# A change to a kernel

A Trainium2 kernel in raw Bass. Each change is traced through the code before it is run; then its result is given, and at the end why.

## The inputs

From the reference program:

~~~python
kernel_name = 'mk_perceiver_d2_seqx_r2_d7f2dc'
~~~

The reference program's inputs, by name, type and shape:

~~~text
x: float32 [1, 512, 512]
ctx_1024: float32 [1, 8192, 512]
mask_S2_ik0: int32 [8192]
L0_xattn_qkv_w: float32 [1536, 512]
L0_xattn_proj_w: float32 [512, 512]
L0_xattn_proj_b: float32 [512]
L0_attn_sin: float32 [2048, 32]
L0_attn_cos: float32 [2048, 32]
L0_attn_decay: float32 [16, 2, 1]
L0_attn_Wq: float32 [512, 512]
L0_attn_Wv: float32 [512, 512]
L0_attn_Wo: float32 [512, 512]
L0_attn_Wg: float32 [512, 512]
L0_attn_ln_g: float32 [512]
L0_attn_ln_b: float32 [512]
L0_ffn_w_gate: float32 [1536, 512]
L0_ffn_w_up: float32 [1536, 512]
L0_ffn_w_down: float32 [512, 1536]
L1_xattn_Wq: float32 [512, 512]
L1_xattn_Wkv: float32 [64, 512]
L1_xattn_Wc: float32 [512, 512]
L1_attn_W_in: float32 [2320, 512]
L1_attn_conv_w: float32 [1280, 4]
L1_attn_conv_b: float32 [1280]
L1_attn_dt_bias: float32 [16]
L1_attn_A_log: float32 [16]
L1_attn_D: float32 [16]
L1_attn_norm_w: float32 [1024]
L1_attn_W_out: float32 [512, 1024]
L1_ffn_w1: float32 [2048, 512]
L1_ffn_conv_w: float32 [2048, 1, 3]
L1_ffn_conv_b: float32 [2048]
L1_ffn_w2: float32 [512, 2048]
~~~

## The kernel

This version passes the check below. Parts that the changes do not touch are left out, as marked.

~~~python
from contextlib import ExitStack
import concourse.bass as bass
from concourse import mybir
F32 = mybir.dt.float32
F16 = mybir.dt.float16
BF16 = mybir.dt.bfloat16
I32 = mybir.dt.int32
U32 = mybir.dt.uint32
ALU = mybir.AluOpType
ACT = mybir.ActivationFunctionType
AX = mybir.AxisListType
RMAX = bass.bass_isa.ReduceOp.max
RADD = bass.bass_isa.ReduceOp.add
P = 128
D = 512
DT = D // P
N = 512
NT = N // P
M = 8192
MT = M // P
CH = 4
NCH = MT // CH
PAIRS = NCH // 2
EPS = 1e-5
ROUND = 12582912.0
FF0 = 1536
F0T = FF0 // P
QB = 32
ATT_H = 16
DH = D // ATT_H
SSM_H = 16
SSM_P = 64
SSM_I = SSM_H * SSM_P
SSM_N = 128
CONV = SSM_I + 2 * SSM_N
CVT = CONV // P
IT = SSM_I // P
PROJ = 2 * SSM_I + 2 * SSM_N + SSM_H
FF1 = 2048
F1T = FF1 // P
QP = PROJ // 4
W_UP = 64.0
NEG = -1e30
Q_SCALE = float(D // 8) ** -0.5
def layout(v, np):
    def arr(name):
        return np.asarray(v[name])
    def blocks32(w):
        o, i = w.shape
        return w.reshape(o // QB, QB, i // P, P // QB, QB).transpose(3, 1, 2, 0, 4).reshape(P, (i // P) * o)
    def columns(x):
        return x.reshape(-1, P).T
# ... lines 53 to 56 left out
    out = {
# ... lines 58 to 70 left out
        "Wk1T": np.tile(wkv[:DH].T, (1, P // DH)), "Wv1T": np.tile(wkv[DH:].T, (1, P // DH)),
# ... lines 72 to 82 left out
def perceiver_kernel(nc, a, out):
    ctx = ExitStack()
    with ctx:
        def sb(name, shape, dt):
            return ctx.enter_context(nc.sbuf_tensor(name, shape, dt))
        def sem(name):
            return ctx.enter_context(nc.semaphore(name))
        X = sb("X", [P, NT, D], F32)
        XN = sb("XN", [P, NT, D], F32)
        XT = sb("XT", [P, DT, N], F32)
        IDENT = sb("IDENT", [P, P], F32)
        ONES = sb("ONES", [P, P], F32)
        MEANW = sb("MEANW", [P, P], F32)
        UPPER = sb("UPPER", [P, P], F32)
        IDENTB = sb("IDENTB", [P, P], BF16)
        FUTUREB = sb("FUTUREB", [P, P], BF16)
        ZROW = sb("ZROW", [1, D], F16)
        MASKI = sb("MASKI", [P, MT], I32)
        MASK = sb("MASK", [P, MT], F32)
        W_RECIP = sb("W_RECIP", [P, 8], F32)
        W_MEAN = sb("W_MEAN", [P, 2], F32)
        MASKC = sb("MASKC", [P, 2, CH], F32)
        EPSC = sb("EPSC", [P, 1], F32)
        STATS = sb("STATS", [P, NT, 6], F32)
        MV = sb("MV", [P, NT, 2], F32)
        STD = sb("STD", [P, NT], F32)
        RSTD = sb("RSTD", [P, NT], F32)
        COLS = sb("COLS", [P, 64], F32)
        SM = sb("SM", [P, 64], F32)
        arena = sb("arena", [P, 178 * 256], F32)
        PS = ctx.enter_context(nc.psum_tensor("PS", [P, 8, 512], F32))
# ... lines 114 to 126 left out
        K = 1024
        def marks(*names):
            return {name: n + 1 for n, name in enumerate(names)}
        PE_MARK = marks("s0_close", "s0_den", "s1_mean", "s1_var", "s4_dt_psum", "s4_sums", "s5_row_psum", "s5_mag_psum", "s5_scale_psum")
        DVE_MARK = marks("s0_mask", "s1_rstd", "w_scale", "s3_memidx", "s4_dtb", "s4_dta", "s4_sums_read", "s4_la", "s5_xinv", "s5_row", "s5_scale",
                          "s5_out_scale")
        ACT_MARK = marks("s1_std", "s3_mks_hi", "s4_softplus", "s4_ela", "s4_rms")
        POOL_MARK = marks("s0_primed", "const_ready", "s1_wall", "s3_primed", "s3_iota", "s3_ones", "s4_pad", "s4_wout", "s5_pad")
# ... lines 135 to 137 left out
        pool_marks = sem("pool_marks")
# ... lines 139 to 156 left out
        def settle(eng):
            eng.sem_inc(settled, 1)
        def norm_tile(dve, stage, t):
            n = NT * stage + t + 1
            dve.bn_stats(STATS[:, t, :], X[:, t, :]).then_inc(ln_stats, 1)
            dve.wait_ge(ln_stats, n)
            dve.bn_aggr(MV[:, t, :], STATS[:, t, :]).then_inc(ln_var, 1)
            dve.wait_ge(ln_std, n)
            dve.reciprocal(RSTD[:, t:t + 1], STD[:, t:t + 1]).then_inc(ln_rstd, 1)
            dve.wait_ge(ln_rstd, n)
            return dve.tensor_scalar(XN[:, t, :], X[:, t, :], MV[:, t, 0:1], RSTD[:, t:t + 1],
                                     ALU.subtract, ALU.mult)
        def norm_act(act, stage):
            for t in range(NT):
                act.wait_ge(ln_var, NT * stage + t + 1)
                act.activation(STD[:, t:t + 1], MV[:, t, 1:2], ACT.Sqrt, bias=EPSC[:, 0:1]).then_inc(ln_std, 1)
        def add_tile(dve, stage, t, scale=None):
            dve.wait_ge(out_psum, NT * stage + t + 1)
            if scale is None:
                ins = dve.tensor_tensor(X[:, t, :], PS[:, 4 + t, :], X[:, t, :], ALU.add)
            else:
                ins = dve.scalar_tensor_tensor(out=X[:, t, :], in0=PS[:, 4 + t, :], scalar=scale, in1=X[:, t, :],
                                               op0=ALU.mult, op1=ALU.add)
            ins.then_inc(x_done, 1)
            dve.wait_ge(x_done, NT * stage + t + 1)
        def turn_tile(pe, stage, t):
            pe.wait_ge(ln_xn, NT * stage + t + 1)
            for c in range(DT):
                ins = pe.transpose(PS[:, c, t * P:(t + 1) * P], XN[:, t, c * P:(c + 1) * P], IDENT[:, :])
                if t == NT - 1:
                    ins.then_inc(xt_psum, 1)
        def keep_warm(pe, bank, rounds):
            with pe.Fori(0, rounds):
                for _ in range(8):
                    pe.matmul(PS[:, bank, 0:P], IDENT[:, :], ONES[:, :], start=True, stop=True)
        def matmul_split(pe, out, weights, moving, c, n):
            (w_hi, w_lo), (m_hi, m_lo) = weights, moving
            pe.matmul(out, w_hi, m_hi, start=(c == 0), stop=False)
            pe.matmul(out, w_hi, m_lo, start=False, stop=False)
            return pe.matmul(out, w_lo, m_hi, start=False, stop=(c == n - 1))
        def transpose_x_act(act, stage):
            for c in range(DT):
                act.wait_ge(xt_psum, DT * stage + c + 1)
                act.copy(XT[:, c, :], PS[:, c, :]).then_inc(xt_ready, 1)
        class Order:
            def __init__(self, eng, s):
                self.eng, self.s, self.n = eng, s, 0
            def __call__(self, ins):
                self.n += 1
                ins.then_inc(self.s, 1)
                self.eng.wait_ge(self.s, self.n)
            def note(self, ins):
                self.n += 1
                ins.then_inc(self.s, 1)
            def wait(self):
                self.eng.wait_ge(self.s, self.n)
        XT_HI = XT[:, 0:2, :].rearrange("p a b -> p (a b)").bitcast(F16).rearrange("p (c n) -> p c n", c=DT)
        XT_LO = XT[:, 2:4, :].rearrange("p a b -> p (a b)").bitcast(F16).rearrange("p (c n) -> p c n", c=DT)
        def split_x_act(act, stage):
            for c in range(DT):
                act.wait_ge(xt_psum, DT * stage + c + 1)
                act.copy(XT_HI[:, c, :], PS[:, c, :]).then_inc(xt_hi, 1)
        def split_x_dve(dve, before):
            for c in range(DT):
                dve.wait_ge(xt_hi, DT * before + c + 1)
                dve.tensor_tensor(XT_LO[:, c, :], PS[:, c, :], XT_HI[:, c, :], ALU.subtract).then_inc(xt_ready, 1)
        ST = view(0, [MT, N])
        CR = view(128 * K, [2, CH, 512])
        CHI = view(144 * K, [2, CH, 512], F16)
        CLO = view(152 * K, [2, CH, 512], F16)
        QHI = view(160 * K, [DT, N], F16)
        QLO = view(164 * K, [DT, N], F16)
        PHI = view(160 * K, [CH, N], F16)
        PLO = view(172 * K, [CH, N], F16)
        PSUMS = view(164 * K, [N])
        RUNMAX = view(168 * K, [N])
        COLMAX = view(170 * K, [N])
        WQ = view(0, [DT, D])
        WK = view(8 * K, [DT, D])
        WQK = view(16 * K, [DT, D])
        PROJT = XN
        WVT = XT
        O = view(0, [NT, D])
        Z = view(8 * K, [DT, D])
        BIAS = view(16 * K, [D])
# ... lines 242 to 268 left out
        BANKS = 8
        AHEAD_SPLIT = 2
        AHEAD_TILES = CH + 1
        AHEAD_BANK = BANKS
# ... lines 273 to 505 left out
        RW = view(18 * K, [4, DT, D])
        STATE = view(50 * K, [DT, N])
        SQ = STATE
        Y = view(58 * K, [DT, N])
        GATE = view(66 * K, [DT, N])
        RSTDB = view(74 * K, [N])
        WABS = view(0, [2, 2048])
        LAM, LNG, LNB = SM[:, 0:DT], SM[:, DT:2 * DT], SM[:, 2 * DT:3 * DT]
# ... lines 514 to 521 left out
        def s1_loads(sp):
            for n, name in enumerate(("WvT", "WqT", "WgT", "WoT")):
                sp.dma_start(RW[:, n], a[name].rearrange("(t p) c -> p t c", p=P)).then_inc(w_in[1], 16)
            for dst, name in ((LAM, "lam"), (LNG, "lng"), (LNB, "lnb")):
                sp.dma_start(dst, a[name]).then_inc(w_in[1], 16)
        def s1_pool(pool, link):
            scale_pieces(pool, 0, 9)
            pool.wait_ge(s1_abs, 8)
            pool.partition_all_reduce(COLS[:, 56:64], COLS[:, 48:56], P, RADD).then_inc(pool_marks, 1)
# ... lines 531 to 618 left out
        UP = view(0, [F0T, N])
        GT = view(24 * K, [F0T, N])
        SG = view(48 * K, [F0T, N])
        PIECE = FF0
        PIECES = 3 * F0T * D // PIECE
        FRAW = view(76 * K, [4, PIECE])
        NBLK = PIECE // QB
        BSC = view(100 * K, [PIECES, NBLK])
        BRC = view(102 * K + 512, [PIECES, NBLK])
        SPLIT = 8
        FW_HI = view(106 * K, [SPLIT, PIECE], F16)
        FW_LO = view(130 * K, [SPLIT, PIECE], F16)
        FWP = view(154 * K, [PIECES - SPLIT, PIECE])
        GU_HI = view(106 * K, [2, DT, FF0], F16)
        GU_LO = view(130 * K, [2, DT, FF0], F16)
        DNW = view(154 * K, [F0T, D])
        TILE_MAG = SM[:, 40:64].rearrange("p (a b) -> p a b", a=2)
        SLICES = 3
        PER = F0T // SLICES
        AM = COLS[:, 8:13]
        AR = COLS[:, 16:21]
        SC = COLS[:, 24:29]
        RC = COLS[:, 32:37]
# ... lines 642 to 663 left out
        def s2_loads(sp):
            for p in range(PIECES):
                if p >= 4:
                    sp.wait_ge(s2_w, p - 3)
                sp.dma_start(FRAW[:, p % 4, :], a["ffnB"][p]).then_inc(s2_raw[p % 4], 16)
# ... lines 669 to 688 left out
        def piece_low(pool, p):
            pool.wait_ge(s2_w_hi, p + 1)
            pool.tensor_tensor(FW_LO[:, p, :], FWP[:, p % 2, :], FW_HI[:, p, :], ALU.subtract).then_inc(s2_w_lo, 1)
        def scale_pieces(pool, start, end):
            for p in range(start, end):
                w = FRAW[:, p % 4, :].rearrange("p (k s) -> p k s", s=QB)
                pool.wait_ge(s2_brc, p + 1)
                pool.tensor_tensor(w, w, BRC[:, p, :].unsqueeze(2).to_broadcast([P, NBLK, QB]),
                                   ALU.mult).then_inc(s2_scaled, 1)
                if 3 <= p < SPLIT + 3:
                    piece_low(pool, p - 3)
        def add_round(act, p):
            act.wait_ge(s2_scaled, p + 1)
            act.activation(FRAW[:, p % 4, :], FRAW[:, p % 4, :], ACT.Copy, bias=ROUND).then_inc(s2_rounded, 1)
            if 2 <= p < SPLIT + 2:
                act.wait_ge(s2_w, p - 1)
                act.activation(FW_HI[:, p - 2, :], FWP[:, p % 2, :], ACT.Copy).then_inc(s2_w_hi, 1)
        def tiles(v, k):
            return v[:, k * PER:(k + 1) * PER, :]
        def s2_pool(pool, link):
            for n in range(4):
                if n == 1:
                    scale_pieces(pool, 9, PIECES)
                pool.wait_ge(s2_mag, n + 1)
                pool.partition_all_reduce(AR[:, n:n + 1], AM[:, n:n + 1], P, RMAX).then_inc(s2_all, 1)
            pool.wait_ge(s2_scale, 4)
            for k in range(SLICES):
                link(pool.tensor_scalar(tiles(UP, k), tiles(UP, k), RC[:, 3:4], ROUND, ALU.mult, ALU.add))
                pool.tensor_scalar(tiles(UP, k), tiles(UP, k), -ROUND, SC[:, 3:4], ALU.add, ALU.mult).then_inc(s2_up_q, 1)
            pool.wait_ge(s2_mag, 5)
            pool.partition_all_reduce(AR[:, 4:5], AM[:, 4:5], P, RMAX).then_inc(s2_all, 1)
        def take_up(act, start, end):
            for g in range(start, end):
                act.wait_ge(s2_up_psum, g + 1)
                act.activation(UP[:, g, :], PS[:, (F0T + g) % 8, :], ACT.Copy, scale=1.0 / W_UP).then_inc(s2_up, 1)
# ... lines 724 to 750 left out
        def s2_dve(dve, link):
            def scale_of(n, last=None):
                dve.wait_ge(s2_all, n + 1)
                if last is not None:
                    link(dve.tensor_scalar(AR[:, n:n + 1], AR[:, n:n + 1], SC[:, last:last + 1], None, ALU.mult))
                link(dve.tensor_scalar(SC[:, n:n + 1], AR[:, n:n + 1], 1.0 / 32767.0, 1e-12, ALU.mult, ALU.max))
                if last is None:
                    dve.reciprocal(RC[:, n:n + 1], SC[:, n:n + 1]).then_inc(s2_scale, 1)
                else:
                    link(dve.reciprocal(RC[:, n:n + 1], SC[:, n:n + 1]))
                    dve.tensor_scalar(RC[:, n:n + 1], RC[:, n:n + 1], SC[:, last:last + 1], None,
                                      ALU.mult).then_inc(s2_scale, 1)
                dve.wait_ge(s2_scale, n + 1)
            dve.wait_ge(s2_tmag, NT)
            dve.tensor_reduce(AM[:, 0:1], TILE_MAG[:, 0, 0:NT], AX.X, ALU.max).then_inc(s2_mag, 1)
            scale_of(0)
            link(dve.tensor_scalar(XN[:, :, :], XN[:, :, :], RC[:, 0:1], ROUND, ALU.mult, ALU.add))
            for t in range(NT):
                dve.tensor_scalar(XN[:, t, :], XN[:, t, :], ROUND, SC[:, 0:1], ALU.subtract, ALU.mult).then_inc(ln_xn, 1)
            split_x_dve(dve, 0)
            def tile_magnitude(n, v, g, copied):
                dve.wait_ge(copied, g + 1)
                dve.tensor_reduce(TILE_MAG[:, n, g:g + 1], v[:, g, :], AX.X, ALU.max,
                                  apply_absolute_value=True).then_inc(s2_tmag, 1)
# ... lines 775 to 778 left out
            dve.wait_ge(s2_tmag, NT + F0T)
            dve.tensor_reduce(AM[:, 1:2], TILE_MAG[:, 0, :], AX.X, ALU.max).then_inc(s2_mag, 1)
            scale_of(1)
            for k in range(SLICES):
# ... lines 783 to 797 left out
            dve.wait_ge(s2_tmag, NT + F0T + 8 + SLICES)
            dve.tensor_reduce(AM[:, 2:3], TILE_MAG[:, 0, 0:SLICES], AX.X, ALU.max).then_inc(s2_mag, 1)
            scale_of(2)
            for g in range(8, F0T):
                tile_magnitude(1, UP, g, s2_up)
            dve.wait_ge(s2_tmag, NT + 2 * F0T + SLICES)
            dve.tensor_reduce(AM[:, 3:4], TILE_MAG[:, 1, :], AX.X, ALU.max).then_inc(s2_mag, 1)
            scale_of(3)
            for k in range(SLICES):
# ... lines 807 to 812 left out
            dve.wait_ge(s2_tmag, NT + 2 * F0T + 2 * SLICES)
            dve.tensor_reduce(AM[:, 4:5], TILE_MAG[:, 1, 0:SLICES], AX.X, ALU.max).then_inc(s2_mag, 1)
            scale_of(4, last=2)
            for k in range(SLICES):
# ... lines 817 to 851 left out
        W12B = view(53 * K, [8, 2048], BF16)
        WQ1 = view(86 * K, [DT, D])
        WK1 = view(94 * K, [DT, P])
        WV1 = view(96 * K, [DT, P])
# ... lines 856 to 859 left out
        QHI3 = view(138 * K, [DT, N], F16)
        QLO3 = view(142 * K, [DT, N], F16)
        QST = view(37 * K, [ATT_H, N], F16)
        SHIFT = view(146 * K, [DT, 2, N], F16)
        TRAW = view(154 * K, [2048])
        TMID = view(162 * K, [2048])
        TOP8 = view(170 * K, [2, NT, 8])
        IDX8 = view(171 * K, [2, NT, 8], U32)
        TOPV = view(172 * K, [NCH, NT])
        TOPI = view(172 * K + 512, [NCH, NT])
        FROM_END = view(173 * K, [NCH, NT], I32)
        FROM_ENDF = view(173 * K + 512, [NCH, NT])
        BEST = view(174 * K, [NT])
        MEMIDX = view(174 * K + 64, [NT], U32)
        NMAX = view(174 * K + 512, [DT, NT, 4])
        MEM = view(154 * K, [NT, D])
        MEMT = view(162 * K, [DT, N])
        MKS = view(170 * K, [N], F16)
        MVAL = view(171 * K, [NT, DH])
        PT = view(106 * K, [16, N])
        ATTT = view(138 * K, [DT, N])
        DEN = view(154 * K, [N])
        WINH = view(0, [4 * DT, QP], F16)
        WINL = view(18 * K + 512, [4 * DT, QP], F16)
        WINRAW = [XN[:, 2 * b:2 * b + 2, :].rearrange("p a b -> p (a b)")[:, 0:QP] for b in range(2)]
        UNITS = NT * ATT_H
        GROUPS = DT
        PAIRS_G = 2 * NT
        ENTRIES = GROUPS * (PAIRS_G + 1)
        MSHIFT = 64.0
        LAG = 4
        s3_clip = sem("s3_clip")
        s3_whole = sem("s3_whole")
        s3_tern = sem("s3_tern")
# ... lines 894 to 897 left out
        s3_piece = sem("s3_piece")
        s3_q_psum = sem("s3_q_psum")
        s3_q_hi = sem("s3_q_hi")
        s3_q_lo = sem("s3_q_lo")
        s3_qst = sem("s3_qst")
# ... lines 903 to 905 left out
        s3_scores = sem("s3_scores")
        s3_max = sem("s3_max")
        s3_idx = sem("s3_idx")
# ... lines 909 to 911 left out
        s3_kv_psum = sem("s3_kv_psum")
        s3_kv = sem("s3_kv")
        s3_entry = sem("s3_entry")
        s3_taken = [sem("s3_taken_even"), sem("s3_taken_odd")]
        s3_row_hi = sem("s3_row_hi")
        s3_logits = sem("s3_logits")
        s3_p = sem("s3_p")
        s3_pv = sem("s3_pv")
        s3_den = sem("s3_den")
        s3_attt = sem("s3_attt")
        def s3_sp(sp):
            sp.wait_ge(s2_w, PIECES)
            sp.dma_start(WQ1, a["Wq1T"].rearrange("(t p) c -> p t c", p=P)).then_inc(w_in[3], 16)
            sp.dma_start(WK1, a["Wk1T"].rearrange("(t p) c -> p t c", p=P)).then_inc(w_in[3], 16)
            sp.dma_start(WV1, a["Wv1T"].rearrange("(t p) c -> p t c", p=P)).then_inc(w_in[3], 16)
            sp.dma_start(WC1, a["Wc1T"].rearrange("(t p) c -> p t c", p=P)).then_inc(w_in[3], 16)
            sp.wait_ge(pool_marks, POOL_MARK["s3_primed"])
            sp.wait_ge(s2_up_psum, F0T)
            with sp.Fori(0, PAIRS) as i:
# ... lines 931 to 935 left out
                for b in range(2):
                    sp.wait_ge(s3_win_lo, i * 2 + b + 1)
                    sp.dma_start(WINRAW[b], a["WinT"][i * 2 + b]).then_inc(s3_win[b], 16)
                sp.wait_ge(s3_clip, i + 1)
                sp.dma_start(TRAW, a["w12"][i]).then_inc(s3_piece, 16)
            for g in range(GROUPS):
                e = shift_entry(g)
                sp.wait_ge(s3_taken[e % 2], e // 2 + 1)
                for r in range(2):
                    sp.dma_start(QST[96 + r:97 + r, 4 * g:4 * g + 4, :], SHIFT[0:4, g, r, :]).then_inc(s3_qst, 16)
            sp.wait_ge(s3_logits, UNITS)
            s4_loads(sp)
        def shift_entry(g):
            return g * (PAIRS_G + 1) + PAIRS_G
        def s3_pool(pool, link):
# ... lines 951 to 958 left out
            with pool.Fori(0, PAIRS) as i:
                for b in range(2):
                    c = i * 2 + b
                    pool.wait_ge(s3_chunk[b], i * 16 + 16)
                    pool.wait_ge(s3_scores, c * CH + 1)
                    settle(pool)
                    pool.tensor_scalar(CHI3[:, b], CR3[:, b], 1.0, 0.0, ALU.mult, ALU.add).then_inc(s3_hi, 1)
                    pool.wait_ge(s3_hi, c + 1 + AHEAD_SPLIT)
                    pool.tensor_tensor(CLO3[:, b], CR3[:, b], CHI3[:, b], ALU.subtract).then_inc(s3_lo, 1)
                    pool.wait_ge(s3_win_hi, c + 1)
                    pool.tensor_tensor(WINL[:, c, :], WINRAW[b], WINH[:, c, :], ALU.subtract).then_inc(s3_win_lo, 1)
            pool.wait_ge(x_done, NT * 3)
            pool.iota(FROM_END, pattern=[[-CH * P, NCH], [0, NT]], base=M, channel_multiplier=0).then_inc(pool_marks, 1)
            pool.wait_ge(s3_tern, 8)
            pool.wait_ge(pool_marks, POOL_MARK["s3_iota"])
            pool.memset(MKS[96:98, :], MSHIFT).then_inc(pool_marks, 1)
            pool.wait_ge(dve_marks, DVE_MARK["s3_memidx"])
            for t in range(NT):
                pool.indirect_dma_start(out=MEM[:, t, :], out_offset=None, in_=a["ctx"],
                                        in_offset=bass.IndirectOffsetOnAxis(ap=MEMIDX[:, t:t + 1], axis=0)
                                        ).then_inc(s3_mem, 16)
        def s3_act(act, link):
            transpose_x_act(act, 3)
            for e in range(DT):
                act.wait_ge(s3_q_psum, e + 1)
                act.copy(QHI3[:, e, :], PS[:, 4 + e, :]).then_inc(s3_q_hi, 1)
            act.wait_ge(s3_q_hi, DT)
            act.wait_ge(s3_q_lo, DT)
            stacked = QST.rearrange("p (g j) n -> p j g n", j=4)
            for r, part in enumerate((QHI3, QLO3, QHI3)):
                for j in range(4):
                    act.dma_start(stacked[r * DH:(r + 1) * DH, j], part[j * DH:(j + 1) * DH, :, :]).then_inc(s3_qst, 16)
            with act.Fori(0, PAIRS) as i:
                for b in range(2):
                    c = i * 2 + b
                    act.wait_ge(s3_win[b], i * 16 + 16)
                    act.activation(WINRAW[b], WINRAW[b], ACT.Copy, scale=W_UP).then_inc(s3_win_up, 1)
                    act.wait_ge(s3_win_up, c + 1)
                    act.activation(WINH[:, c, :], WINRAW[b], ACT.Copy).then_inc(s3_win_hi, 1)
            for c in range(DT):
                act.wait_ge(s3_memt_psum, c + 1)
                act.copy(MEMT[:, c, :], PS[:, c, :]).then_inc(s3_memt, 1)
            act.wait_ge(s3_kv_psum, 1)
            act.activation(MKS[0:96, :], PS[0:96, 4, :], ACT.Copy, scale=float(DH) ** -0.5).then_inc(act_marks, 1)
            def shift_hi(g):
                e = shift_entry(g)
                act.wait_ge(s3_entry, e + 1)
                act.activation(SHIFT[0:4, g, 0, :], PS[0:4, 2 * (e % 2), :], ACT.Copy,
                               scale=1.0 / MSHIFT).then_inc(s3_row_hi, 1)
            shift_hi(0)
            for n in range(UNITS):
                act.wait_ge(s3_logits, n + 1)
                if n >= 16:
                    act.wait_ge(s3_pv, n // 4 - 3)
                act.activation(PT[:, n % 16, :], PS[:, 4 + n % 2, :], ACT.Exp).then_inc(s3_p, 1)
                if n % 16 == 10 and n // 16 < GROUPS - 1:
                    shift_hi(n // 16 + 1)
            norm_act(act, 4)
        def s3_dve(dve, link):
            for e in range(DT):
                dve.wait_ge(s3_q_hi, e + 1)
                dve.tensor_tensor(QLO3[:, e, :], PS[:, 4 + e, :], QHI3[:, e, :], ALU.subtract).then_inc(s3_q_lo, 1)
            with dve.Fori(0, PAIRS) as i:
                for b in range(2):
                    c = i * 2 + b
                    for t in range(NT):
                        dve.wait_ge(s3_scores, c * CH + t + 1 + AHEAD_TILES)
                        settle(dve)
                        dve.max(TOP8[:, b, t, :], PS[:, b * CH + t, :]).then_inc(s3_max, 1)
                    for t in range(NT):
                        dve.wait_ge(s3_max, c * CH + t + 1)
                        settle(dve)
                        dve.max_index(IDX8[:, b, t, :], TOP8[:, b, t, :], PS[:, b * CH + t, :]).then_inc(s3_idx, 1)
                    dve.tensor_copy(TOPV[:, c, :], TOP8[:, b, :, 0])
                    dve.wait_ge(s3_idx, c * CH + CH + AHEAD_BANK)
                    dve.tensor_copy(TOPI[:, c, :], IDX8[:, b, :, 0])
                dve.wait_ge(s3_piece, i * 16 + 16)
                dve.tensor_scalar(TMID, TRAW, W_RECIP[:, bass.ds(i, 1)], 1.0, ALU.mult, ALU.min).then_inc(s3_clip, 1)
                dve.wait_ge(s3_clip, i + 2)
                dve.tensor_scalar(TMID, TMID, -1.0, ROUND, ALU.max, ALU.add).then_inc(s3_whole, 1)
                dve.wait_ge(s3_whole, i + 1)
                dve.tensor_scalar(W12B[:, i, :], TMID, ROUND, None, ALU.subtract).then_inc(s3_tern, 1)
            dve.wait_ge(pool_marks, POOL_MARK["s3_iota"])
            link(dve.tensor_copy(FROM_ENDF, FROM_END))
            link(dve.tensor_reduce(BEST, TOPV.rearrange("p c t -> p t c"), AX.X, ALU.max))
            link(dve.tensor_tensor(TOPI, FROM_ENDF, TOPI, ALU.subtract))
            link(dve.tensor_tensor(TOPV, TOPV, BEST.unsqueeze(1).to_broadcast([P, NCH, NT]), ALU.is_equal))
            link(dve.tensor_tensor(TOPI, TOPI, TOPV, ALU.mult))
            link(dve.tensor_reduce(BEST, TOPI.rearrange("p c t -> p t c"), AX.X, ALU.max))
            dve.tensor_scalar(MEMIDX, BEST, -1.0, float(M), ALU.mult, ALU.add).then_inc(dve_marks, 1)
            dve.wait_ge(s3_kv_psum, 2)
            dve.wait_ge(act_marks, ACT_MARK["s3_mks_hi"])
            dve.scalar_tensor_tensor(out=MKS[64:96, :], in0=PS[64:96, 4, :], scalar=float(DH) ** -0.5,
                                     in1=MKS[64:96, :], op0=ALU.mult, op1=ALU.subtract).then_inc(s3_kv, 1)
            dve.tensor_copy(MVAL, PS[:, 5, 0:NT * DH].rearrange("p (a b) -> p a b", a=NT)).then_inc(s3_kv, 1)
            def take_max(e):
                g, i = e // (PAIRS_G + 1), e % (PAIRS_G + 1)
                dve.wait_ge(s3_entry, e + 1)
                bank = 2 * (e % 2)
                dve.tensor_reduce(NMAX[:, g, i // 2, 2 * (i % 2):2 * (i % 2) + 2], PS[:, bank:bank + 2, :], AX.X, ALU.max,
                                  negate=True).then_inc(s3_taken[e % 2], 1)
            def shift_lo(g):
                e = shift_entry(g)
                dve.wait_ge(s3_row_hi, g + 1)
                dve.scalar_tensor_tensor(out=SHIFT[0:4, g, 1, :], in0=PS[0:4, 2 * (e % 2), :], scalar=1.0 / MSHIFT,
                                         in1=SHIFT[0:4, g, 0, :], op0=ALU.mult, op1=ALU.subtract
                                         ).then_inc(s3_taken[e % 2], 1)
            def weighted(g):
                dve.wait_ge(s3_pv, 4 * g + 4)
                dve.reciprocal(DEN, PS[:, 7, :]).then_inc(s3_den, 1)
                dve.wait_ge(s3_den, g + 1)
                dve.tensor_tensor(ATTT[:, g, :], PS[:, 6, :], DEN, ALU.mult).then_inc(s3_attt, 1)
            for e in range(ENTRIES):
                g, i = e // (PAIRS_G + 1), e % (PAIRS_G + 1)
                if i < PAIRS_G:
                    take_max(e)
                    if g and i == 0:
                        shift_lo(g - 1)
                    if g >= 2 and i == 5:
                        weighted(g - 2)
            shift_lo(GROUPS - 1)
            for g in range(GROUPS - 2, GROUPS):
# ... lines 1081 to 1084 left out
        def s3_pe(pe):
            pe.wait_ge(w_in[3], 64)
            for e in range(DT):
# ... lines 1088 to 1092 left out
                ins.then_inc(s3_q_psum, 1)
            pe.wait_ge(s3_q_lo, DT)
            with pe.Fori(0, PAIRS) as i:
                for b in range(2):
# ... lines 1097 to 1099 left out
                    for t in range(NT):
                        pe.wait_ge(s3_idx, c * CH + t + 1)
                        bank = PS[:, b * CH + t, :]
                        cols = slice(t * P, (t + 1) * P)
                        for e in range(DT):
                            pe.matmul(bank, QHI3[:, e, cols], CHI3[:, b, e, :], start=(e == 0), stop=False)
                            pe.matmul(bank, QHI3[:, e, cols], CLO3[:, b, e, :], start=False, stop=False)
                            ins = pe.matmul(bank, QLO3[:, e, cols], CHI3[:, b, e, :], start=False,
                                            stop=(e == DT - 1))
                        ins.then_inc(s3_scores, 1)
            pe.wait_ge(s3_idx, MT + AHEAD_BANK)
            keep_warm(pe, 7, 6)
            pe.wait_ge(s3_mem, 16 * NT)
# ... lines 1113 to 1117 left out
            for c in range(DT):
                ins = pe.matmul(PS[:, 4, :], WK1[:, c, :], MEMT[:, c, :], start=(c == 0), stop=(c == DT - 1))
            ins.then_inc(s3_kv_psum, 1)
            for t in range(NT):
                for c in range(DT):
                    ins = pe.matmul(PS[:, 5, t * DH:(t + 1) * DH], MEMT[:, c, t * P:(t + 1) * P], WV1[:, c, 0:DH],
                                    start=(c == 0), stop=(c == DT - 1))
            ins.then_inc(s3_kv_psum, 1)
            pe.wait_ge(s3_kv, 2)
            pe.wait_ge(s3_qst, 12 * 16)
            pe.wait_ge(pool_marks, POOL_MARK["s3_ones"])
            def entry(e):
                g, i = e // (PAIRS_G + 1), e % (PAIRS_G + 1)
                bank = 2 * (e % 2)
                if e >= 2:
                    pe.wait_ge(s3_taken[e % 2], e // 2)
                if i < PAIRS_G:
                    t, pair = i // 2, i % 2
                    for k in range(2):
                        h = 4 * g + 2 * pair + k
                        ins = pe.matmul(PS[:, bank + k, :], QST[0:96, h, t * P:(t + 1) * P], MKS[0:96, :],
                                        start=True, stop=True)
                else:
                    pe.wait_ge(s3_taken[(e - 1) % 2], (e - 1) // 2 + 1)
                    for t in range(NT):
                        ins = pe.matmul(PS[0:4, bank, t * P:(t + 1) * P], NMAX[:, g, t, :], IDENT[:, :],
                                        start=True, stop=True)
                ins.then_inc(s3_entry, 1)
            def shifted(n):
                g, m, j = n // 16, (n // 4) % 4, n % 4
                if n % 16 == 0:
                    pe.wait_ge(s3_qst, 12 * 16 + 32 * (g + 1))
                if n >= 2:
                    pe.wait_ge(s3_p, n - 1)
                pe.matmul(PS[:, 4 + n % 2, :], MKS[0:98, m * P:(m + 1) * P], QST[0:98, 4 * g + j, :],
                          start=True, stop=True).then_inc(s3_logits, 1)
            def weigh(b):
                g, m = b // 4, b % 4
                pe.wait_ge(s3_p, 4 * b + 4)
                if m == 0 and g:
                    pe.wait_ge(s3_attt, g)
                for bank in (6, 7):
                    for j in range(4):
                        left = MVAL[:, m, :] if bank == 6 else ONES[:, 0:DH]
                        ins = pe.matmul(PS[DH * j:DH * (j + 1), bank, :], left, PT[:, (4 * b + j) % 16, :],
                                        start=(m == 0), stop=(m == NT - 1))
                ins.then_inc(s3_pv, 1)
            first = PAIRS_G + 1 + 4
            steps = (0, 2, 4, 6, 9, 10, 12, 14, 15)
            for e in range(first):
                entry(e)
            for n in range(UNITS + LAG):
                if n < UNITS:
                    shifted(n)
                    if n % 16 in steps:
                        e = first + 9 * (n // 16) + steps.index(n % 16)
                        if e < ENTRIES:
                            entry(e)
                if n >= LAG and (n - LAG) % 4 == 3:
                    weigh((n - LAG) // 4)
            pe.wait_ge(s3_attt, DT)
            for t in range(NT):
                for c in range(DT):
# ... lines 1181 to 1186 left out
        WIN_HI = view(0, [DT, PROJ], F16)
        WIN_LO = view(18 * K + 512, [DT, PROJ], F16)
        WOUT = view(37 * K, [IT, D])
        XBC = view(85 * K, [CVT, N + 3])
        CV = view(106 * K, [CVT, N])
        ZG = view(127 * K, [NT, SSM_I])
        YS = view(143 * K, [NT, SSM_I])
        DTX = view(85 * K, [SSM_I + SSM_P])
        WDTX = view(90 * K, [SSM_I])
        DECAY = view(94 * K, [SSM_H, P])
        BNAT = view(163 * K, [P])
        HS = view(102 * K, [SSM_I])
        TMP = view(159 * K, [SSM_I])
        YT_HI = view(106 * K, [IT, N], F16)
        YT_LO = view(114 * K, [IT, N], F16)
        WOUT_HI = view(0, [IT, D], F16)
        WOUT_LO = view(8 * K, [IT, D], F16)
        SMALL = 164 * K
        CONVW = view(SMALL, [CVT, 4])
        CONVB = view(SMALL + 256, [CVT])
        DTB = view(SMALL + 512, [SSM_H])
        ALOG = view(SMALL + 768, [SSM_H])
        SSMD = view(SMALL + 1024, [SSM_H])
        NORMW = view(SMALL + 1280, [IT])
        DTV = view(SMALL + 1536, [NT, SSM_H])
        DTA = view(SMALL + 1792, [NT, SSM_H])
        DTVA = view(SMALL + 1536, [2 * NT, SSM_H])
        SUMS = view(SMALL + 3584, [2, NT, SSM_H])
        DTE = view(SMALL + 2048, [NT, SSM_H])
        LA = view(SMALL + 4096, [3, NT, SSM_H])
        ELA = view(SMALL + 5120, [3, NT, SSM_H])
        NLA = view(SMALL + 2304, [NT, SSM_H])
        MS = view(SMALL + 3072, [NT])
        RMS = view(SMALL + 3328, [NT])
# ... lines 1221 to 1244 left out
        def heads(v, n=SSM_H):
            return v.rearrange("p (h c) -> p h c", h=n)
        def s4_loads(sp):
            sp.dma_start(WOUT, a["WoutT"].rearrange("(t p) c -> p t c", p=P)).then_inc(w_in[4], 16)
        def s4_sp(sp):
            sp.wait_ge(x_done, NT * 4)
            for dst, name in ((CONVW, "convw"), (CONVB, "convb"), (NORMW, "normw")):
                sp.dma_start(dst, a[name]).then_inc(small_in, 16)
            for dst, name in ((DTB, "dtb"), (ALOG, "alog"), (SSMD, "ssmd")):
                sp.dma_start(dst, a[name].partition_broadcast(P)).then_inc(small_in, 16)
        def s4_pool(pool, link):
            pool.wait_ge(x_done, NT * 4)
            pool.memset(XBC[:, :, 0:3], 0.0).then_inc(pool_marks, 1)
            pool.wait_ge(act_marks, ACT_MARK["s4_ela"])
            for q in range(NT):
# ... lines 1260 to 1324 left out
        def s4_dve(dve, link):
# ... lines 1326 to 1328 left out
            dve.scalar_tensor_tensor(out=DTV, in0=PS[:, 6, :].rearrange("p (t c) -> p t c", t=NT)[:, :, P - SSM_H:],
                                     scalar=1.0 / W_UP, in1=DTB.unsqueeze(1).to_broadcast([P, NT, SSM_H]),
                                     op0=ALU.mult, op1=ALU.add).then_inc(dve_marks, 1)
            dve.wait_ge(act_marks, ACT_MARK["s4_softplus"])
            link(dve.scalar_tensor_tensor(out=DTV, in0=DTV, scalar=0.0, in1=DTE, op0=ALU.max, op1=ALU.add))
            link(dve.tensor_scalar(ALOG, ALOG, -1.0, None, ALU.mult))
            dve.tensor_tensor(DTA, DTV, ALOG.unsqueeze(1).to_broadcast([P, NT, SSM_H]), ALU.mult).then_inc(dve_marks, 1)
            dve.wait_ge(pool_marks, POOL_MARK["s4_pad"])
            for g in range(CVT):
                dve.wait_ge(s4_conv_in, g + 1)
# ... lines 1339 to 1497 left out
        XQT = view(85 * K, [DT, N], BF16)
        HT = view(89 * K, [F1T, N + 2])
        CO = view(122 * K, [F1T, N])
        HQ = view(154 * K, [F1T, N], BF16)
        ROWSC = view(170 * K, [N])
        AMX = view(172 * K, [N])
        FCW = view(0, [F1T, 3])
        FCB = view(1 * K, [F1T])
        HABS = view(2 * K, [4, N])
        TAP1 = view(10 * K, [2, N])
        XCL = COLS[:, 0:4]
        XSC = COLS[:, 4:8]
        XINV = COLS[:, 8:12]
        HCL = COLS[:, 12:16]
        HSC = COLS[:, 16:20]
        OSC = COLS[:, 20:24]
# ... lines 1514 to 1523 left out
        def s5_sp(sp):
            sp.wait_ge(x_done, NT * 5)
            sp.dma_start(FCW, a["fconvw"]).then_inc(small_in, 16)
            sp.dma_start(FCB, a["fconvb"]).then_inc(small_in, 16)
# ... lines 1528 to 1563 left out
        def quantise_row_tile(dve, link, t):
            link(norm_tile(dve, 5, t))
            link(dve.tensor_reduce(XCL[:, t:t + 1], XN[:, t, :], AX.X, ALU.max, apply_absolute_value=True))
            link(dve.tensor_scalar(XCL[:, t:t + 1], XCL[:, t:t + 1], 1e-5, None, ALU.max))
            link(dve.reciprocal(XSC[:, t:t + 1], XCL[:, t:t + 1]))
            link(dve.tensor_scalar(XSC[:, t:t + 1], XSC[:, t:t + 1], 127.0, None, ALU.mult))
            link(dve.tensor_scalar(XN[:, t, :], XN[:, t, :], XSC[:, t:t + 1], ROUND, ALU.mult, ALU.add))
            dve.tensor_scalar(XN[:, t, :], XN[:, t, :], ROUND, None, ALU.subtract).then_inc(ln_xn, 1)
# ... lines 1572 to 1642 left out
        def _(sp):
            for part in (s0_sp, s3_sp, s4_sp, s5_sp):
                part(sp)
            sp.wait_ge(x_done, NT * 6)
            sp.dma_start(out.rearrange("(t p) c -> p t c", p=P), X[:, :, :]).then_inc(out_done, 16)
            sp.wait_ge(out_done, 16)
        @block.gpsimd
        def _(pool):
            link = Order(pool, pool_order)
            setup_pool(pool, link)
            for part in (s0_pool, s1_pool, s2_pool, s3_pool, s4_pool, s5_pool):
                part(pool, link)
        @block.scalar
        def _(act):
            link = Order(act, act_order)
            act.wait_ge(pool_marks, POOL_MARK["const_ready"])
            for part in (s0_act, s1_act, s2_act, s3_act, s4_act, s5_act):
                part(act, link)
        @block.vector
        def _(dve):
            link = Order(dve, dve_order)
            dve.wait_ge(x_in, 16)
            dve.wait_ge(pool_marks, POOL_MARK["const_ready"])
            for part in (s0_dve, s1_dve, s2_dve, s3_dve, s4_dve, s5_dve):
                part(dve, link)
        @block.tensor
        def _(pe):
            pe.wait_ge(pool_marks, POOL_MARK["const_ready"])
            for part in (s0_pe, s1_pe, s2_pe, s3_pe, s4_pe, s5_pe):
                part(pe)
def kernel(**inputs):
# ... lines 1674 to 1679 left out
    for name, value in layout(inputs, np).items():
        value = np.ascontiguousarray(value)
        arrays[f"in_{name}"] = value
        aps[name] = nc.dram_tensor(f"in_{name}", value.shape, mb.dt.from_np(value.dtype), kind="ExternalInput").ap()
    out = nc.dram_tensor("out_latents", (N, D), F32, kind="ExternalOutput").ap()
# ... lines 1685 to 1688 left out
~~~

## The check

Each version is built for the chip and then run in the instruction-level simulator with its race detector on. The run must end, and the outputs must be finite and agree with the reference within bounds. A version can fail by a data race, a semaphore race, a deadlock, NaN or inf, wrong values, a read of memory that it has not written, or a refusal by the build. The simulator fills memory that was never written with NaN and refuses most reads of bytes that still belong to an earlier tile.

## Change 1, to the kernel above

~~~diff
--- before.py
+++ after.py
@@ -940,8 +940,11 @@
                 sp.dma_start(TRAW, a["w12"][i]).then_inc(s3_piece, 16)
             for g in range(GROUPS):
                 e = shift_entry(g)
-                sp.wait_ge(s3_taken[e % 2], e // 2 + 1)
                 for r in range(2):
+                    if r == 0:
+                        sp.wait_ge(s3_row_hi, g + 1)
+                    else:
+                        sp.wait_ge(s3_taken[e % 2], e // 2 + 1)
                     sp.dma_start(QST[96 + r:97 + r, 4 * g:4 * g + 4, :], SHIFT[0:4, g, r, :]).then_inc(s3_qst, 16)
             sp.wait_ge(s3_logits, UNITS)
             s4_loads(sp)
@@ -971,23 +974,17 @@
             pool.iota(FROM_END, pattern=[[-CH * P, NCH], [0, NT]], base=M, channel_multiplier=0).then_inc(pool_marks, 1)
             pool.wait_ge(s3_tern, 8)
             pool.wait_ge(pool_marks, POOL_MARK["s3_iota"])
-            pool.memset(MKS[96:98, :], MSHIFT).then_inc(pool_marks, 1)
             pool.wait_ge(dve_marks, DVE_MARK["s3_memidx"])
             for t in range(NT):
                 pool.indirect_dma_start(out=MEM[:, t, :], out_offset=None, in_=a["ctx"],
                                         in_offset=bass.IndirectOffsetOnAxis(ap=MEMIDX[:, t:t + 1], axis=0)
                                         ).then_inc(s3_mem, 16)
+            pool.memset(MKS[96:98, :], MSHIFT).then_inc(pool_marks, 1)
         def s3_act(act, link):
             transpose_x_act(act, 3)
             for e in range(DT):
                 act.wait_ge(s3_q_psum, e + 1)
                 act.copy(QHI3[:, e, :], PS[:, 4 + e, :]).then_inc(s3_q_hi, 1)
-            act.wait_ge(s3_q_hi, DT)
-            act.wait_ge(s3_q_lo, DT)
-            stacked = QST.rearrange("p (g j) n -> p j g n", j=4)
-            for r, part in enumerate((QHI3, QLO3, QHI3)):
-                for j in range(4):
-                    act.dma_start(stacked[r * DH:(r + 1) * DH, j], part[j * DH:(j + 1) * DH, :, :]).then_inc(s3_qst, 16)
             with act.Fori(0, PAIRS) as i:
                 for b in range(2):
                     c = i * 2 + b
@@ -995,6 +992,12 @@
                     act.activation(WINRAW[b], WINRAW[b], ACT.Copy, scale=W_UP).then_inc(s3_win_up, 1)
                     act.wait_ge(s3_win_up, c + 1)
                     act.activation(WINH[:, c, :], WINRAW[b], ACT.Copy).then_inc(s3_win_hi, 1)
+            act.wait_ge(s3_q_hi, DT)
+            act.wait_ge(s3_q_lo, DT)
+            stacked = QST.rearrange("p (g j) n -> p j g n", j=4)
+            for r, part in enumerate((QHI3, QLO3, QHI3)):
+                for j in range(4):
+                    act.dma_start(stacked[r * DH:(r + 1) * DH, j], part[j * DH:(j + 1) * DH, :, :]).then_inc(s3_qst, 16)
             for c in range(DT):
                 act.wait_ge(s3_memt_psum, c + 1)
                 act.copy(MEMT[:, c, :], PS[:, c, :]).then_inc(s3_memt, 1)
@@ -1021,23 +1024,27 @@
             with dve.Fori(0, PAIRS) as i:
                 for b in range(2):
                     c = i * 2 + b
-                    for t in range(NT):
-                        dve.wait_ge(s3_scores, c * CH + t + 1 + AHEAD_TILES)
-                        settle(dve)
-                        dve.max(TOP8[:, b, t, :], PS[:, b * CH + t, :]).then_inc(s3_max, 1)
-                    for t in range(NT):
-                        dve.wait_ge(s3_max, c * CH + t + 1)
-                        settle(dve)
-                        dve.max_index(IDX8[:, b, t, :], TOP8[:, b, t, :], PS[:, b * CH + t, :]).then_inc(s3_idx, 1)
+                    for t in range(NT + 1):
+                        if t < NT:
+                            dve.wait_ge(s3_scores, c * CH + t + 1 + AHEAD_TILES)
+                            settle(dve)
+                            dve.max(TOP8[:, b, t, :], PS[:, b * CH + t, :]).then_inc(s3_max, 1)
+                        if t:
+                            dve.wait_ge(s3_max, c * CH + t)
+                            settle(dve)
+                            dve.max_index(IDX8[:, b, t - 1, :], TOP8[:, b, t - 1, :],
+                                          PS[:, b * CH + t - 1, :]).then_inc(s3_idx, 1)
                     dve.tensor_copy(TOPV[:, c, :], TOP8[:, b, :, 0])
                     dve.wait_ge(s3_idx, c * CH + CH + AHEAD_BANK)
                     dve.tensor_copy(TOPI[:, c, :], IDX8[:, b, :, 0])
-                dve.wait_ge(s3_piece, i * 16 + 16)
-                dve.tensor_scalar(TMID, TRAW, W_RECIP[:, bass.ds(i, 1)], 1.0, ALU.mult, ALU.min).then_inc(s3_clip, 1)
-                dve.wait_ge(s3_clip, i + 2)
-                dve.tensor_scalar(TMID, TMID, -1.0, ROUND, ALU.max, ALU.add).then_inc(s3_whole, 1)
-                dve.wait_ge(s3_whole, i + 1)
-                dve.tensor_scalar(W12B[:, i, :], TMID, ROUND, None, ALU.subtract).then_inc(s3_tern, 1)
+                    if b == 0:
+                        dve.wait_ge(s3_piece, i * 16 + 16)
+                        dve.tensor_scalar(TMID, TRAW, W_RECIP[:, bass.ds(i, 1)], 1.0, ALU.mult,
+                                          ALU.min).then_inc(s3_clip, 1)
+                        dve.wait_ge(s3_clip, i + 2)
+                        dve.tensor_scalar(TMID, TMID, -1.0, ROUND, ALU.max, ALU.add).then_inc(s3_whole, 1)
+                        dve.wait_ge(s3_whole, i + 1)
+                        dve.tensor_scalar(W12B[:, i, :], TMID, ROUND, None, ALU.subtract).then_inc(s3_tern, 1)
             dve.wait_ge(pool_marks, POOL_MARK["s3_iota"])
             link(dve.tensor_copy(FROM_ENDF, FROM_END))
             link(dve.tensor_reduce(BEST, TOPV.rearrange("p c t -> p t c"), AX.X, ALU.max))
@@ -1046,11 +1053,9 @@
             link(dve.tensor_tensor(TOPI, TOPI, TOPV, ALU.mult))
             link(dve.tensor_reduce(BEST, TOPI.rearrange("p c t -> p t c"), AX.X, ALU.max))
             dve.tensor_scalar(MEMIDX, BEST, -1.0, float(M), ALU.mult, ALU.add).then_inc(dve_marks, 1)
-            dve.wait_ge(s3_kv_psum, 2)
             dve.wait_ge(act_marks, ACT_MARK["s3_mks_hi"])
             dve.scalar_tensor_tensor(out=MKS[64:96, :], in0=PS[64:96, 4, :], scalar=float(DH) ** -0.5,
                                      in1=MKS[64:96, :], op0=ALU.mult, op1=ALU.subtract).then_inc(s3_kv, 1)
-            dve.tensor_copy(MVAL, PS[:, 5, 0:NT * DH].rearrange("p (a b) -> p a b", a=NT)).then_inc(s3_kv, 1)
             def take_max(e):
                 g, i = e // (PAIRS_G + 1), e % (PAIRS_G + 1)
                 dve.wait_ge(s3_entry, e + 1)
@@ -1065,15 +1070,27 @@
                                          ).then_inc(s3_taken[e % 2], 1)
             def weighted(g):
                 dve.wait_ge(s3_pv, 4 * g + 4)
-                dve.reciprocal(DEN, PS[:, 7, :]).then_inc(s3_den, 1)
-                dve.wait_ge(s3_den, g + 1)
-                dve.tensor_tensor(ATTT[:, g, :], PS[:, 6, :], DEN, ALU.mult).then_inc(s3_attt, 1)
+                if g < GROUPS - 1:
+                    dve.tensor_copy(DEN, PS[:, 7, :]).then_inc(s3_den, 1)
+                    dve.tensor_copy(ATTT[:, g, :], PS[:, 6, :]).then_inc(s3_den, 1)
+                    dve.wait_ge(s3_den, 3 * g + 2)
+                    dve.reciprocal(DEN, DEN).then_inc(s3_den, 1)
+                    dve.wait_ge(s3_den, 3 * g + 3)
+                    dve.tensor_tensor(ATTT[:, g, :], ATTT[:, g, :], DEN, ALU.mult).then_inc(s3_attt, 1)
+                    dve.wait_ge(s3_attt, g + 1)
+                else:
+                    dve.reciprocal(DEN, PS[:, 7, :]).then_inc(s3_den, 1)
+                    dve.wait_ge(s3_den, 3 * g + 1)
+                    dve.tensor_tensor(ATTT[:, g, :], PS[:, 6, :], DEN, ALU.mult).then_inc(s3_attt, 1)
             for e in range(ENTRIES):
                 g, i = e // (PAIRS_G + 1), e % (PAIRS_G + 1)
                 if i < PAIRS_G:
-                    take_max(e)
                     if g and i == 0:
                         shift_lo(g - 1)
+                    take_max(e)
+                    if e == 2:
+                        dve.wait_ge(s3_kv_psum, 2)
+                        dve.tensor_copy(MVAL, PS[:, 7, 0:NT * DH].rearrange("p (a b) -> p a b", a=NT)).then_inc(s3_kv, 1)
                     if g >= 2 and i == 5:
                         weighted(g - 2)
             shift_lo(GROUPS - 1)
@@ -1118,12 +1135,7 @@
             for c in range(DT):
                 ins = pe.matmul(PS[:, 4, :], WK1[:, c, :], MEMT[:, c, :], start=(c == 0), stop=(c == DT - 1))
             ins.then_inc(s3_kv_psum, 1)
-            for t in range(NT):
-                for c in range(DT):
-                    ins = pe.matmul(PS[:, 5, t * DH:(t + 1) * DH], MEMT[:, c, t * P:(t + 1) * P], WV1[:, c, 0:DH],
-                                    start=(c == 0), stop=(c == DT - 1))
-            ins.then_inc(s3_kv_psum, 1)
-            pe.wait_ge(s3_kv, 2)
+            pe.wait_ge(s3_kv, 1)
             pe.wait_ge(s3_qst, 12 * 16)
             pe.wait_ge(pool_marks, POOL_MARK["s3_ones"])
             def entry(e):
@@ -1151,21 +1163,32 @@
                     pe.wait_ge(s3_p, n - 1)
                 pe.matmul(PS[:, 4 + n % 2, :], MKS[0:98, m * P:(m + 1) * P], QST[0:98, 4 * g + j, :],
                           start=True, stop=True).then_inc(s3_logits, 1)
-            def weigh(b):
+            def values():
+                for t in range(NT):
+                    for c in range(DT):
+                        ins = pe.matmul(PS[:, 7, t * DH:(t + 1) * DH], MEMT[:, c, t * P:(t + 1) * P], WV1[:, c, 0:DH],
+                                        start=(c == 0), stop=(c == DT - 1))
+                ins.then_inc(s3_kv_psum, 1)
+            def weigh(b, bank):
                 g, m = b // 4, b % 4
-                pe.wait_ge(s3_p, 4 * b + 4)
+                if bank == 6:
+                    pe.wait_ge(s3_p, 4 * b + 4)
+                    if b == 0:
+                        pe.wait_ge(s3_kv, 2)
                 if m == 0 and g:
-                    pe.wait_ge(s3_attt, g)
-                for bank in (6, 7):
-                    for j in range(4):
-                        left = MVAL[:, m, :] if bank == 6 else ONES[:, 0:DH]
-                        ins = pe.matmul(PS[DH * j:DH * (j + 1), bank, :], left, PT[:, (4 * b + j) % 16, :],
-                                        start=(m == 0), stop=(m == NT - 1))
-                ins.then_inc(s3_pv, 1)
+                    pe.wait_ge(s3_den, 3 * (g - 1) + (2 if bank == 6 else 1))
+                for j in range(4):
+                    left = MVAL[:, m, :] if bank == 6 else ONES[:, 0:DH]
+                    ins = pe.matmul(PS[DH * j:DH * (j + 1), bank, :], left, PT[:, (4 * b + j) % 16, :],
+                                    start=(m == 0), stop=(m == NT - 1))
+                if bank == 7:
+                    ins.then_inc(s3_pv, 1)
             first = PAIRS_G + 1 + 4
             steps = (0, 2, 4, 6, 9, 10, 12, 14, 15)
             for e in range(first):
                 entry(e)
+                if e == 1:
+                    values()
             for n in range(UNITS + LAG):
                 if n < UNITS:
                     shifted(n)
@@ -1173,8 +1196,11 @@
                         e = first + 9 * (n // 16) + steps.index(n % 16)
                         if e < ENTRIES:
                             entry(e)
-                if n >= LAG and (n - LAG) % 4 == 3:
-                    weigh((n - LAG) // 4)
+                if n >= LAG and n % 4 == 3:
+                    weigh((n - LAG) // 4, 6)
+                if n >= LAG + 5 and n % 4 == 1:
+                    weigh((n - LAG - 2) // 4, 7)
+            weigh(UNITS // 4 - 1, 7)
             pe.wait_ge(s3_attt, DT)
             for t in range(NT):
                 for c in range(DT):
~~~

### Trace

1. The diff, hunk by hunk.
- `s3_sp`: the r=0 row DMA waits `s3_row_hi`, the r=1 DMA waits `s3_taken`. Touches QST[96:98], SHIFT, `s3_qst`.
- `s3_pool`: the memset of MKS[96:98] moves behind the four indirect DMAs (`s3_ones` mark).
- `s3_act`: the twelve QST DMAs move behind the WIN loop.
- `s3_dve` loop: `max` and `max_index` interleave; the ternary piece moves from after b=1 to after b=0.
- `s3_dve` tail: the `s3_kv_psum` wait goes; the MVAL copy moves to e==2 and reads bank 7.
- `weighted`: groups 0-2 copy banks 7 and 6 out first; `s3_den` counts three per group. `shift_lo` goes before `take_max`.
- `s3_pe`: the value matmuls become `values()` in bank 7 after entry 1; `weigh` splits by bank with later slots and `s3_den` waits.

2. SP rows. Does r=0 read SHIFT[0:4,g,0] too early? `shift_hi(g)` writes it and increments `s3_row_hi`, one per group in ACT order, so g+1 is the right value. r=1 keeps its count: for g=0, e=8, value 5 is takes 0,2,4,6 plus `shift_lo(0)`. For g=1, e=17, value 9 is the odd takes 1..15 plus `shift_lo(1)`. Can an early row increment satisfy the PE's `s3_qst` 192? `row_hi` 1 needs entry 8, which follows that wait. Could group 1 rows fill 224? Entry 17 runs at n=9, after the wait at n=0; entry 26 at n=25 follows the wait at n=16. No mixing of counts is possible.

3. Memset. MKS is at 170K for 1 KiB, over TOP8 (256 bytes at 170K). The ternary piece now finishes before the last b=1, so `s3_tern` 8 no longer implies that TOP8 is free. The memset, however, now sits behind `dve_marks` `s3_memidx`, whose increment follows every TOP8 use on the DVE, with linked completions between. The mark order stays iota 5, ones 6; the PE waits 6 before any MKS use. Closed by `pool.wait_ge(dve_marks, DVE_MARK["s3_memidx"])`. The indirect DMAs already had that wait.

4. QST DMAs. QST is 37K to 53K. WINL ends at 18944+18560=37504 bytes, under 37888, and W12B starts at 53K, so the WIN loop leaves QST alone. Sources QHI3 and QLO3 (138K to 146K) are next overwritten by ATTT, whose writes descend from the PE's `s3_qst` 192 wait. Nobody in the WIN loop waits on `s3_qst`. The `s3_q_hi` and `s3_q_lo` waits moved with the DMAs.

5. Interleaved max. Trip c=0: t=0 does max 0; t=1 does max 1, waits `s3_max` 1, indexes tile 0; t=4 waits 4, indexes tile 3. For c=15, t=4 waits 64 of 64. Index increments stay in tile order, and each index reads bank b*4+t-1, which the PE refills only after that tile's `s3_idx`, eight ahead. TOPV follows the wait for all four maxes; TOPI waits for all indexes. `settle` still fires eight times per chunk.

6. Ternary at b=0. Can DVE waiting for `s3_piece` before chunk 2i+1 lock up? SP issues TRAW(i) after its WIN waits and `s3_clip` i+1, met by the DVE piece i-1 with the primed one. The pool, even for c=2i+1, needs `s3_scores` only through chunk 2i-1, and the PE needs `s3_idx` only through 2i-3; DVE has finished those. SP's chunk-load waits and the priming are partly left out; the printed lines give no cycle.
Does removing the trailing ternary chain uncover the last TOPV and TOPI copies? The first `link` after the loop is on the FROM_ENDF copy, behind them on a strict FIFO engine. The Trainium skill's Vector page warns that adjacent same-engine reads can be stale without a wait, and says a semaphore or one intervening op removes this; here both stand before the BEST reduce.

7. K and V. DVE's MKS[64:96] step loses `s3_kv_psum` 2, but `s3_mks_hi` comes from ACT after `s3_kv_psum` 1, so bank 4 is complete and ACT has finished reading. PE waits `s3_kv` 1, runs entries 0 and 1 (banks 0-3), then `values()` into bank 7. Bank 7's earlier users are scores, already behind `s3_idx` MT+8, and `keep_warm` on the PE itself. The four column groups are opened one after another with a start each; the Trainium skill's PSUM page says a start clears bits, not data, and each earlier group is finished, so its sums stay.
MVAL: DVE take 2 needs entry 2, which follows `values()`; then `s3_kv_psum` 2. MVAL at 171K covers IDX8, dead by then. PE's first use is `weigh(0,6)` at n=7, with `s3_kv` 2; that same wait precedes `weigh(0,7)` at n=9, so bank 7 is not overwritten under the copy.

8. `weigh` slots. Bank 6 for b runs at n=4b+7, giving b=0 at 7 and b=15 at 67. Bank 7 runs at 4b+9, giving b=0 at 9 and b=14 at 65, and b=15 after the loop. Every b gets both banks once, `s3_pv` totals 16. PT slot reuse: exp 16 waits `s3_pv` 1, now after bank 7 at n=9; the PE needs only exp 7 to pass n=9, so no cycle. The s3_p wait of bank 6 precedes bank 7's read of the same PT slots.

9. Bank handover. Counts: g=0 copies give `s3_den` 1 and 2, reciprocal 3; g=1 gives 4,5,6; g=2 gives 7,8,9; g=3 waits 10. `weigh(4,6)` waits 2, `weigh(8,6)` waits 5, `weigh(12,6)` waits 8: the bank 6 copy each time. Bank 7 waits 1, 4, 7, its own copy. DEN is not overwritten early: `dve.wait_ge(s3_attt, g + 1)` follows each multiply of groups 0-2.
Is there a cycle? `weighted(0)` follows take 23 (entry 23 at n=18) and waits `s3_pv` 4, from n=21. PE between: entry 24 needs take 22, entry 25 at n=22 needs take 23, both before `weighted(0)`; n=23 then gets 2. For `weighted(1)`, take 32 is entry n=34, `s3_pv` 8 comes at n=37, and entries 33 and 34 at n=36 and 38 need takes 31 and 32; n=39 gets 5. `weighted(2)` follows `shift_lo(3)` (entry 35 at n=41, `shift_hi(3)` after exp 42), waits `s3_pv` 12 from n=53, and feeds n=55. The lines around the last two calls are partly left out.

10. `shift_lo` before `take_max`. At e=18 DVE waits `row_hi` 2, from ACT after exp 10, which needs shifted(10). PE issues shifted(10) before entry 18 at n=10; entry 18 needs even takes through 16, and entry 19 at n=12 needs `shift_lo(1)`. No wait points backwards. Parities differ between the swapped pair, so the counts hold.

11. Late overlaps: WOUT loads over QST still after `s3_logits` 64; DEN covers MEM at 154K, read long before by the PE; the output projection follows `s3_attt` 4. The new copies are DVE reads of one PSUM tensor each into SBUF fp32, legal by the Trainium skill's PSUM page.

12. Weighing: no fault was found. The riskiest new access is the reuse of banks 6 and 7 by the next group, closed by `pe.wait_ge(s3_den, 3 * (g - 1) + (2 if bank == 6 else 1))`; next is the MKS memset over TOP8, closed by the `s3_memidx` wait. The forecast is a pass, with residual doubt in the unprinted loads and tail.

Verdict before the run: it passes the check (chance of passing: 90 in 100).

### Result

The version passed the check. It also gave the right result on a Trainium2 chip.

## Why change 1 passed

A near version failed with a data race:

~~~text
RaceCondition: Single-core race (core 0)
WRITE(arena) without proper synchronization with prior op WRITE(arena) which is DVE instruction #710, but this WRITE is only synchronized with DVE instructions through #709.
Prior Instruction I-2837 : DVE Max out=[dt.float32@arena_set+43552:[[45568, 128], [1, 8]]] in=[dt.float32@PS_set+2048:[[4096, 128], [1, 512]]]  update:S[s3_max]++1
Current Instruction I-565 :  PL Memset wait:S[pool_marks]>=5 out=[dt.float16@arena_set+8836096:[[91136, 2], [1, 512]]] mode=Const constant=21504  update:S[pool_marks]++1
~~~

From that version to this one:

~~~diff
--- before.py
+++ after.py
@@ -975,5 +975,4 @@
             pool.wait_ge(s3_tern, 8)
             pool.wait_ge(pool_marks, POOL_MARK["s3_iota"])
-            pool.memset(MKS[96:98, :], MSHIFT).then_inc(pool_marks, 1)
             pool.wait_ge(dve_marks, DVE_MARK["s3_memidx"])
             for t in range(NT):
@@ -981,4 +980,5 @@
                                         in_offset=bass.IndirectOffsetOnAxis(ap=MEMIDX[:, t:t + 1], axis=0)
                                         ).then_inc(s3_mem, 16)
+            pool.memset(MKS[96:98, :], MSHIFT).then_inc(pool_marks, 1)
         def s3_act(act, link):
             transpose_x_act(act, 3)
@@ -1199,5 +1199,5 @@
                 if n >= LAG and n % 4 == 3:
                     weigh((n - LAG) // 4, 6)
-                if n > LAG and n % 4 == 1:
+                if n >= LAG + 5 and n % 4 == 1:
                     weigh((n - LAG - 2) // 4, 7)
             weigh(UNITS // 4 - 1, 7)
~~~

The easiest break was the `MKS[96:98, :]` memset. MKS starts at 170K, and TOP8's 256 bytes lie at the same place.

In the starting kernel the ternary piece followed both chunks of a trip, so `pool.wait_ge(s3_tern, 8)` also covered the last `dve.max`. The change moves that piece under `if b == 0:`, so `s3_tern` reaches 8 before the last b=1 chunk. The memset now follows `pool.wait_ge(dve_marks, DVE_MARK["s3_memidx"])`, whose increment comes after every TOP8 use.

The near version left the memset ahead of that wait. Its message pairs DVE Max, writing at arena element 43552 (170K+128 bytes: b=1, t=0) from bank 4, with the PL Memset, which is synchronized only through #709. #709 is likely the ternary piece's last instruction and #710 the max right after it. The deciding rule, that a wait orders only what precedes its increment, comes from the code and the message.

The other differing line is a separate matter, not run on its own. `n > LAG` would admit n=5 and call `weigh(-1, 7)`: PT slots 12 to 15 before any exp wrote them, bank 7 before the `s3_kv` 2 wait, and an extra `s3_pv`. With `n >= LAG + 5` the first call is n=9, b=0.

The trace in hindsight. The forecast was right. Step 3 decided it: it saw that `s3_tern` 8 no longer frees TOP8 and named the `s3_memidx` wait, the protection that the near version lacked. Step 8 has the right first bank 7 slot, n=9 for b=0.

Recounted: `s3_taken` 5 and 9, WINL's end at 37504 bytes, `s3_den` 2, 5, 8 and 1, 4, 7 with 10 last, entries 23 and 32 at n=18 and n=34.

Step 6 rested on the unprinted chunk-load waits and priming, step 9 on the partly printed last `weighted` calls; the pass settles both for this build in the simulator. The chip's right result is one run.

To carry over. When a block that signals a semaphore is moved earlier in a loop, check every consumer that relied on that signal to cover later work too, here a memset into bytes shared with the loop's buffer. When one call is split into delayed slots, compute the index at the first admitted trip.
